# A change to a kernel

A Trainium2 kernel in raw Bass. Each change is traced through the code before it is run; then its result is given, and at the end why.

## The inputs

The reference program's inputs, by name, type and shape:

~~~text
x: float32 [32, 128, 256]
ctx_512: float32 [32, 128, 128]
L0_attn_in_proj_w: float32 [1024, 256]
L0_attn_conv_w: float32 [512, 1, 4]
L0_attn_conv_b: float32 [512]
L0_attn_x_proj_w: float32 [32, 512]
L0_attn_dt_proj_w: float32 [512, 16]
L0_attn_dt_proj_b: float32 [512]
L0_attn_D_param: float32 [512]
L0_attn_out_proj_w: float32 [256, 512]
L0_xattn_Wq: float32 [256, 256]
L0_xattn_bq: float32 [256]
L0_xattn_Wk: float32 [128, 256]
L0_xattn_bk: float32 [256]
L0_xattn_Wv: float32 [128, 256]
L0_xattn_bv: float32 [256]
L0_ffn_centroids: float32 [8, 256]
L0_ffn_ln_g: float32 [8, 256]
L0_ffn_ln_b: float32 [8, 256]
L0_ffn_w1: float32 [8, 1024, 256]
L0_ffn_b1: float32 [8, 1024]
L0_ffn_w2: float32 [8, 256, 1024]
L0_ffn_b2: float32 [8, 256]
~~~

## The kernel

This version passes the check below. Parts that the changes do not touch are left out, as marked.

~~~python
from contextlib import ExitStack
import concourse.bass as bass
from concourse import mybir
F32 = mybir.dt.float32
F32R = mybir.dt.float32r
I32 = mybir.dt.int32
ALU = mybir.AluOpType
ACT = mybir.ActivationFunctionType
X = mybir.AxisListType.X
P = 128
EPS = 1e-5
def decoder_program(nc, x, ctx, ctx_t, in_w_t, dt_w_t, dt_b, out_w_t, wq_t, wk_t, wv, bv, lane_w,
                    w1_t, w2_t, b2, out):
    NB, T, D = x.shape
    C = ctx.shape[2]
    DI = out_w_t.shape[0]
    NS = dt_w_t.shape[0]
    E, _, F = w1_t.shape
    assert T == P and C == P and NS <= 31
    KD, KI, KF = D // P, DI // P, F // P
    GB = 4
    G = NB // GB
    GT = GB * T
    TILES = NB
    SLOTS = TILES + E - 1
    RING = 4
    SP_ = 40
    assert SLOTS <= SP_ and G == 8 and E == G and KI == GB and SLOTS % RING == 3
    rows_dram = nc.dram_tensor("token_rows", (NB * T, 2 * D), F32, kind="Internal").ap()
    with ExitStack() as stack:
# ... lines 31 to 34 left out
        def split(ap, n):
            return ap.rearrange("p (n w) -> p n w", n=n)
        bank = [stack.enter_context(nc.psum_tensor(f"bank{i}", [P, 512], F32)) for i in range(8)]
        x_flat = sb("x_flat", NB * D)
        arena = sb("arena", 10240)
        x_res = split(x_flat[:, :], NB)
        ident = sb("ident", P)
        ones = sb("ones", P)
        before = sb("before", P)
# ... lines 44 to 61 left out
        affs = split(sb("affs", TILES * E)[:, :], TILES)
        def take(ap, spots):
            out_, at = {}, 0
            for name, n in spots:
                out_[name] = ap[:, at:at + n]
                at += n
            assert at <= ap.shape[1], (at, ap.shape)
            return out_
        lane_parts = [("conv_w", 4 * KI), ("conv_b", KI), ("d", KI), ("xp", KI * NS), ("bq", KD), ("bk", KD),
                      ("cent", KD * E), ("ln_g", KD * E), ("ln_b", KD * E), ("b1", E * KF)]
        lane_sb = sb("lane_sb", sum(n for _, n in lane_parts))
        L = take(lane_sb[:, :], lane_parts)
        conv_w_sb, conv_b_sb, d_sb, xpw_sb = split(L["conv_w"], KI), L["conv_b"], L["d"], split(L["xp"], KI)
        bq_sb, bk_sb, cent_sb = L["bq"], L["bk"], split(L["cent"], KD)
        WEIGHTS_AT = 98272
        class Placed:
            def __init__(self, at):
                self.at = at
            def __call__(self, name, n, dt=F32):
                t = nc.alloc_sbuf_tensor_at(name, [P, n], dt, offset=self.at)
                self.at += 4 * ((n + 7) // 8 * 8)
                return t[:, :]
        put = Placed(WEIGHTS_AT)
        w1_sb = put("w1_sb", E * KD * F)
        w2_sb = put("w2_sb", E * KF * D)
        weights_end = put.at
# ... lines 88 to 93 left out
        xnA = split(put("xnA", GB * D), GB)
# ... lines 95 to 98 left out
        uu, inw_raw = split(uu_flat, KI), split(uu_flat, KD)
        yv = split(put("yv", KI * GT), KI)
        sp = split(put("sp", GB * DI), GB)
        alpha_all = put("alpha_all", GT)
        diag = put("diag", GT)
        outw_sb = split(put("outw", KI * D), KI)
        assert put.at <= weights_end
        B = take(arena[:, :], [("row", GB * 2 * D), ("xlT", KD * GT), ("pr", GT), ("xn", GB * D), ("xnT", KD * GT),
                               ("q", GT), ("prT", GT), ("gT", GT), ("cT", GT), ("c", GT), ("xl", GB * D),
                               ("wk", KD * C), ("wqk", KD * C), ("wv", D), ("bv", D)])
        xnB, xlB = split(B["xn"], GB), split(B["xl"], GB)
        xnTB, xlTB = split(B["xnT"], KD), split(B["xlT"], KD)
        row = B["row"].rearrange("p (j h d) -> p j h d", j=GB, h=2)
# ... lines 112 to 126 stand in the diff
        routing_tmp = sb("routing_tmp", 3 * E)[:, :]
        iotas = sb("iotas", E + 2 * TILES + P + SP_)
        Im = take(iotas[:, :], [("e8", E), ("k128", TILES), ("lane", P), ("slot", SP_), ("tok", TILES)])
        gather_cols, scatter_cols = sb("gather_cols", RING, I32), sb("scatter_cols", 2, I32)
        gather_col = [gather_cols[:, k:k + 1] for k in range(RING)]
        scatter_col = [scatter_cols[:, k:k + 1] for k in range(2)]
        idx = sb("idx", 4 * TILES + 3 * SP_, I32)
        pos_i, hi_i, lo_i = (idx[:, k * TILES:(k + 1) * TILES] for k in range(3))
        gather_i, scatter_i, expert_i = (idx[:, 4 * TILES + k * SP_:4 * TILES + (k + 1) * SP_] for k in range(3))
        names = """ld_x0 ld_x1 ld_x ld_inw ld_lane ld_dt ld_outw ld_wb ld_ct ld_c ld_w1 ld_w2 ld_b2
            fills_set dt_zeroed ident_set consts_set neg_d_set dt_rowsum dt_rounded dt_split inw_hi_set inw_lo_set
            a_transposed a_xnT_hi a_xnT_lo a_x_done a_z_done a_first_tap a_taps a_xs a_gz
            a_xp_done a_b_hi a_b_lo a_dt_done a_abs a_exp a_ln a_twice_relu a_sp_sum a_exp_a a_exp_a1 a_alpha a_diag
            a_alpha_rows a_alpha_copied a_alpha_zeroed a_u a_scan a_y a_gated a_out_done a_resid
            b_prep b_prep_copied b_transposed b_xnT_ready b_q_done b_q_ready b_scores b_max b_top b_neg b_probs b_rcp
# ... lines 142 to 148 stand in the diff
        gath = [sem(f"d_gathered_{i}") for i in range(RING)]
        scat = [S[f"d_scattered_{i}"] for i in range(2)]
        def ln_stats(dve, which, g):
            stats, mv, var, _ = ln_tmp[which]
            s = lns[which]
            dve.nop(nofuse=True)
            for j in range(GB):
                nc.vector.bn_stats(stats[:, j, :], x_flat[:, bass.ds(g * (GB * D) + j * D, D)]).then_inc(s["stats"], 1)
            for j in range(GB):
                dve.wait_ge(s["stats"], GB * g + j + 1)
                dve.nop(nofuse=True)
                nc.vector.bn_aggr(mv[:, j, :], stats[:, j, :]).then_inc(s["aggr"], 1)
            dve.wait_ge(s["aggr"], GB * g + GB)
# ... lines 162 to 174 left out
        def x_tile(g, j):
            return x_flat[:, bass.ds(g * (GB * D) + j * D, D)]
        PEEL = 4
        LOOP = SLOTS // RING * RING
        block = stack.enter_context(nc.Block())
        @block.sync
        def _(sp_):
            xv = x.rearrange("b t d -> t b d")
            sp_.dma_start(x_res[:, 0:GB, :], xv[:, 0:GB, :]).then_inc(S["ld_x0"], 16)
            sp_.dma_start(lane_sb[:, :], lane_w).then_inc(S["ld_lane"], 16)
            sp_.wait_ge(S["dt_zeroed"], 1)
            for at in (0, 32, 64):
                sp_.dma_start(dtw_raw[at:at + NS, 0:DI], dt_w_t).then_inc(S["ld_dt"], 16)
                sp_.dma_start(dtw_raw[at + NS:at + NS + 1, 0:DI], dt_b.rearrange("(o n) -> o n", o=1)) \
                    .then_inc(S["ld_dt"], 16)
            sp_.dma_start(x_res[:, GB:2 * GB, :], xv[:, GB:2 * GB, :]).then_inc(S["ld_x1"], 16)
            sp_.dma_start(outw_sb, out_w_t.rearrange("(c p) n -> p c n", p=P)).then_inc(S["ld_outw"], 16)
            sp_.dma_start(x_res[:, 2 * GB:NB, :], xv[:, 2 * GB:NB, :]).then_inc(S["ld_x"], 16)
            sp_.dma_start(wq_sb, wq_t.rearrange("(k p) n -> p k n", p=P)).then_inc(S["ld_wb"], 16)
            sp_.dma_start(wk_sb, wk_t.rearrange("(k p) n -> p k n", p=P)).then_inc(S["ld_wb"], 16)
            sp_.dma_start(B["wv"], wv).then_inc(S["ld_wb"], 16)
            sp_.dma_start(B["bv"], bv.rearrange("(o n) -> o n", o=1).broadcast_to([P, D])).then_inc(S["ld_wb"], 16)
            ctv = ctx_t.rearrange("b c t -> c b t")
            cv = ctx.rearrange("b t c -> t b c")
            sp_.dma_start(split(cT_sb, GB), ctv[:, 0:GB, :]).then_inc(S["ld_ct"], 16)
            sp_.dma_start(c_sb, cv[:, 0:GB, :]).then_inc(S["ld_c"], 16)
            def expert_weights(e):
                sp_.dma_start(split(w1_sb[:, bass.ds(e * (KD * F), KD * F)], KD),
                              w1_t[bass.ds(e, 1)].rearrange("o (k p) f -> p (o k) f", p=P)).then_inc(S["ld_w1"], 16)
                sp_.dma_start(split(w2_sb[:, bass.ds(e * (KF * D), KF * D)], KF),
                              w2_t[bass.ds(e, 1)].rearrange("o (k p) d -> p (o k) d", p=P)).then_inc(S["ld_w2"], 16)
            def next_ct(g):
                sp_.wait_ge(S["b_scores"], g + 1)
                sp_.dma_start(split(cT_sb, GB), ctv[:, bass.ds((g + 1) * GB, GB), :]).then_inc(S["ld_ct"], 16)
            def next_c(g):
                sp_.wait_ge(S["b_g_done"], g + 1)
                sp_.dma_start(c_sb, cv[:, bass.ds((g + 1) * GB, GB), :]).then_inc(S["ld_c"], 16)
            def rows_out(g):
                sp_.wait_ge(S["b_xhat"], GB * g + GB)
                sp_.wait_ge(S["b_base"], GB * g + GB)
                sp_.dma_start(rows_dram.rearrange("(b t) w -> t b w", t=T)[:, bass.ds(g * GB, GB), :],
                              B["row"].rearrange("p (j w) -> p j w", j=GB)).then_inc(S["b_rows_out"], 16)
            next_ct(0)
            sp_.wait_ge(S["a_resid"], 2 * G)
            with sp_.Fori(0, G - 2) as g:
                next_ct(g + 1)
                next_c(g)
                expert_weights(g)
                rows_out(g)
            next_c(G - 2)
            expert_weights(G - 2)
            rows_out(G - 2)
# ... lines 227 to 232 stand in the diff
            nc.gpsimd.memset(dtw_raw, 0.0).then_inc(S["dt_zeroed"], 1)
            nc.gpsimd.memset(mhalf, -0.5).then_inc(S["fills_set"], 1)
            nc.gpsimd.memset(ones[:, :], 1.0).then_inc(S["fills_set"], 1)
            nc.gpsimd.memset(b_stack.bitcast(F32), 0.0).then_inc(S["fills_set"], 1)
            pool.wait_ge(S["fills_set"], 3)
            nc.gpsimd.affine_select(out=ident[:, :], in_=ones[:, :], compare_op=ALU.is_equal, fill=0.0, base=0,
                                    pattern=[[-1, P]], channel_multiplier=1).then_inc(S["ident_set"], 1)
            nc.gpsimd.affine_select(out=before[:, :], in_=ones[:, :], compare_op=ALU.is_gt, fill=0.0, base=0,
                                    pattern=[[1, P]], channel_multiplier=-1).then_inc(S["ident_set"], 1)
            nc.gpsimd.memset(b_stack[0:NS + 1, :].bitcast(F32), 1.0).then_inc(S["fills_set"], 1)
            pool.wait_ge(S["ident_set"], 2)
            pool.wait_ge(S["fills_set"], 4)
            nc.gpsimd.memset(b_stack[64:64 + NS + 1, :].bitcast(F32), 1.0).then_inc(S["fills_set"], 1)
            pool.wait_ge(S["fills_set"], 5)
            def gated(g, par):
                for c in range(KI):
                    pool.wait_ge(S["a_y"], KI * g + c + 1)
                    nc.gpsimd.tensor_tensor(yv[:, c, :], yv[:, c, :], gz[par][:, c, :], ALU.mult) \
# ... lines 251 to 253 left out
            for name, base, step, per_lane in (("e8", -E, 1, 0), ("k128", 0, P, 0), ("lane", 0, 1, 0),
                                               ("slot", 0, 1, 0), ("tok", 1, P, 1)):
                nc.gpsimd.iota(Im[name], pattern=[[step, Im[name].shape[1]]], base=base, channel_multiplier=per_lane,
# ... lines 257 to 259 left out
            with pool.Fori(0, (G - 4) // 2) as it:
                for k in range(2):
                    ln_rstd(pool, 0, 2 * it + k + 3)
                    gated(2 * it + k + 1, (k + 1) % 2)
# ... lines 264 to 273 left out
            def base_rows(g):
                if not isinstance(g, int) or g > 0:
# ... lines 276 to 296 left out
            with pool.Fori(1, G - 3) as i:
# ... lines 298 to 301 left out
            def gather(s, k, after=None):
                if after is not None:
                    pool.wait_ge(S["d_xT_done"], after + 1)
                    pool.nop(nofuse=True)
                nc.gpsimd.tensor_copy(gather_col[k], gather_i[:, bass.ds(s, 1)]).then_inc(S["d_gather_col"], 1)
                if after is not None:
                    pool.wait_ge(S["d_o_ready"], after + 1)
                pool.wait_ge(S["d_gather_col"], s + 1)
                pool.nop(nofuse=True)
                nc.gpsimd.indirect_dma_start(
                    out=slot_rows[:, k, :], out_offset=None, in_=rows_dram,
                    in_offset=bass.IndirectOffsetOnAxis(ap=gather_col[k], axis=0)).then_inc(gath[k], 16)
            def scatter(s, k):
                pool.wait_ge(S["d_o_ready"], s + 1)
                pool.nop(nofuse=True)
                nc.gpsimd.tensor_copy(scatter_col[k], scatter_i[:, bass.ds(s, 1)]).then_inc(S["d_scatter_col"], 1)
                pool.wait_ge(S["d_scatter_col"], s + 1)
                pool.nop(nofuse=True)
                nc.gpsimd.indirect_dma_start(
                    out=out.rearrange("b t d -> (b t) d"), in_=o_d[:, k, :], in_offset=None,
                    out_offset=bass.IndirectOffsetOnAxis(ap=scatter_col[k], axis=0),
# ... lines 323 to 325 left out
            pool.wait_ge(S["c_map"], 1)
            for s in range(RING):
                gather(s, s)
            pool.wait_ge(S["c_map"], 2)
            def serve(s, k, more=True):
                if more:
                    gather(s + RING, k, after=s)
                scatter(s, k % 2)
            with pool.Fori(0, LOOP // RING - 1) as it:
                for k in range(RING):
                    serve(RING * it + k, k)
            for s in range(LOOP - RING, SLOTS):
                serve(s, s % RING, s + RING < SLOTS)
            pool.wait_ge(scat[0], 16 * ((SLOTS + 1) // 2))
            pool.wait_ge(scat[1], 16 * (SLOTS // 2))
        @block.tensor
        def _(pe):
            matmul = nc.tensor.matmul
            def transpose_xn(g):
                pe.wait_ge(lns[0]["out"], GB * g + GB)
                for k in range(KD):
                    if not isinstance(g, int) or g > 0:
                        pe.wait_ge(S["a_gz"], KI * (g - 1) + k + 1)
                    for j in range(GB):
                        mm = nc.tensor.transpose(bank[k][:, j * P:(j + 1) * P], xnA[:, j, k * P:(k + 1) * P], ident[:, :])
                    mm.then_inc(S["a_transposed"], 1)
            def in_proj(g, c, first_col, to, done):
# ... lines 353 to 356 left out
                for k in range(KD):
                    pe.wait_ge(S["a_xnT_lo"], KD * g + k + 1)
                    mm = matmul(to, lhs[k], xnT_lo[:, k, :], start=False, stop=(k == KD - 1))
                mm.then_inc(done, 1)
            def x_part(g):
                for c in range(KI):
                    if not isinstance(g, int) or g > 0:
# ... lines 364 to 372 left out
            def x_proj(g, par):
                for c in range(KI):
                    pe.wait_ge(S["a_xs"], KI * g + c + 1)
                    mm = matmul(bank[6][0:NS, :], xpw_sb[:, c, :], xs[par][:, c, :], start=(c == 0), stop=(c == KI - 1))
                mm.then_inc(S["a_xp_done"], 1)
            def dt_proj(g):
# ... lines 379 to 385 left out
                for j in range(GB):
                    mm = matmul(bank[6][:, 2 * j:2 * j + 2], b_stack[:, j * P:(j + 1) * P], dtw_stack[:, DI:DI + 2],
                                start=True, stop=True)
                mm.then_inc(S["a_dt_done"], 1)
            def alpha_rows(g):
                for j in range(GB):
                    pe.wait_ge(S["a_diag"], GB * g + j + 1)
                    mm = matmul(bank[7][:, j * P:(j + 1) * P], ones[:, :], diag[:, j * P:(j + 1) * P],
                                start=True, stop=True)
                mm.then_inc(S["a_alpha_rows"], 1)
            def out_proj(g):
                pe.wait_ge(S["a_gated"], KI * g + KI)
                for j in range(GB):
                    for c in range(KI):
                        mm = matmul(bank[j // 2][:, (j % 2) * D:(j % 2) * D + D],
                                    yv[:, c, j * P:(j + 1) * P], outw_sb[:, c, :], start=(c == 0), stop=(c == KI - 1))
                    mm.then_inc(S["a_out_done"], 1)
            def step_a(g, par, has_prev=True, has_next=True):
                x_proj(g, par)
# ... lines 405 to 423 left out
            with pe.Fori(0, (G - 4) // 2) as it:
                for k in range(2):
                    step_a(2 * it + k + 1, (k + 1) % 2)
# ... lines 427 to 442 left out
            for e in range(KD):
                mm = matmul(bank[4][:, 2 * C + 4:2 * C + 5], bq_sb[:, e:e + 1].broadcast_to([P, P]),
                            bk_sb[:, e:e + 1], start=(e == 0), stop=(e == KD - 1))
            mm.then_inc(S["b_prep"], 1)
            def transpose_b(src, done):
                for k in range(KD):
                    for j in range(GB):
                        mm = nc.tensor.transpose(bank[k][:, j * P:(j + 1) * P], src[:, j, k * P:(k + 1) * P], ident[:, :])
                    mm.then_inc(done, 1)
# ... lines 452 to 454 left out
            def xl_t(n, n_xn):
                pe.wait_ge(lns[2]["out"], GB * n + GB)
                pe.wait_ge(S["b_xnT_ready"], KD * n_xn)
                transpose_b(xlB, S["b_xl_transposed"])
            def q_part(n):
                pe.wait_ge(S["b_xnT_ready"], KD * n + KD)
                for k in range(KD):
                    mm = matmul(bank[4][:, :], wqk[:, k, :], xnTB[:, k, :], start=(k == 0), stop=(k == KD - 1))
                mm.then_inc(S["b_q_done"], 1)
            def scores(n):
                pe.wait_ge(S["b_q_ready"], n + 1)
                pe.wait_ge(S["ld_ct"], 16 * n + 16)
                for j in range(GB):
                    mm = matmul(bank[5][:, j * P:(j + 1) * P], B["q"][:, j * P:(j + 1) * P],
                                cT_sb[:, j * P:(j + 1) * P], start=True, stop=True)
                mm.then_inc(S["b_scores"], 1)
            def probs_t(i):
                pe.wait_ge(S["b_probs"], GB * i + GB)
                for j in range(GB):
                    mm = nc.tensor.transpose(bank[6][:, j * P:(j + 1) * P], pr[:, j, :], ident[:, :])
                mm.then_inc(S["b_prT_done"], 1)
            def g_part(i, stages):
# ... lines 477 to 479 left out
                for j in range(GB):
                    mm = matmul(bank[7][:, j * P:(j + 1) * P], c_sb[:, j, :], B["prT"][:, j * P:(j + 1) * P],
                                start=True, stop=True)
                mm.then_inc(S["b_g_done"], 1)
            def v_part(i):
                pe.wait_ge(S["b_gT_ready"], i + 1)
                for j in range(GB):
                    if j % 2 == 0 and (not isinstance(i, int) or i > 0):
                        pe.wait_ge(S["b_x2"], GB * (i - 1) + j + 2)
                    matmul(bank[2 + j // 2][:, (j % 2) * D:(j % 2) * D + D], B["gT"][:, j * P:(j + 1) * P],
                           B["wv"], start=True, stop=True).then_inc(S["b_v_done"], 1)
            def stage(n, with_shift=True, with_aff=True):
                if with_shift:
                    pe.wait_ge(S["b_xnT_ready"], KD * n + KD)
                    for j in range(GB):
                        for k in range(KD):
                            mm = matmul(bank[7][:, GB * E + j:GB * E + j + 1], xnTB[:, k, j * P:(j + 1) * P],
                                        bk_proj[:, k:k + 1], start=(k == 0), stop=(k == KD - 1))
                if with_aff:
                    pe.wait_ge(S["b_xlT_ready"], KD * (n - 3) + KD)
                    for j in range(GB):
                        for k in range(KD):
                            mm = matmul(bank[7][:, j * E:(j + 1) * E], xlTB[:, k, j * P:(j + 1) * P],
                                        cent_sb[:, k, :], start=(k == 0), stop=(k == KD - 1))
                mm.then_inc(S["b_stage_done"], 1)
# ... lines 505 to 531 left out
            with pe.Fori(1, G - 3) as i:
                step_b(i)
            step_b(G - 3)
            step_b(G - 2, has_xn=False)
            step_b(G - 1, has_next=False, has_xn=False)
            pe.wait_ge(S["b_xlT_ready"], KD * (G - 1))
            xl_t(G - 1, G)
            pe.wait_ge(S["b_stage_copied"], G + 2)
            stage(G + 2, with_shift=False)
            pe.wait_ge(S["c_step"], 5)
            matmul(bank[0][:, 0:TILES * E], before[:, :], Rm["hot"], start=True, stop=True)
            matmul(bank[1][:, 0:TILES * E], ones[:, :], Rm["hot"], start=True, stop=True).then_inc(S["c_prefix"], 1)
            for j in range(TILES):
                pe.wait_ge(S["c_slots"], j // GB + 1)
                mm = matmul(bank[2][:, 0:2 * SP_], split(Cm["lo_hot"], TILES)[:, j, :],
                            split(Cm["hi_val"], TILES)[:, j, :], start=(j == 0), stop=(j == TILES - 1))
# ... lines 548 to 614 stand in the diff
            act.dma_start(inw_raw, in_w_t.rearrange("(k p) n -> p k n", p=P)).then_inc(S["ld_inw"], 16)
            def copy_xnT(g):
                for k in range(KD):
                    act.wait_ge(S["a_transposed"], KD * g + k + 1)
                    act_(xnT_hi[:, k, :], bank[k][:, :], ACT.Copy).then_inc(S["a_xnT_hi"], 1)
            def first_tap(g):
                for c in range(KI):
                    act.wait_ge(S["a_x_done"], KI * g + c + 1)
                    act_(xc[:, c, :], bank[2 + c][:, :], ACT.Identity, bias=conv_b_sb[:, c:c + 1],
                         scale=conv_w_sb[:, c, 3:4]).then_inc(S["a_first_tap"], 1)
            def silu_x(g, par):
                for c in range(KI):
                    act.wait_ge(S["a_taps"], 3 * KI * g + 2 * KI + c + 1)
                    act_(xs[par][:, c, :], xc[:, c, :], ACT.Silu).then_inc(S["a_xs"], 1)
            def silu_z(g, par):
                for c in range(KI):
                    act.wait_ge(S["a_z_done"], KI * g + c + 1)
                    act_(gz[par][:, c, :], bank[c][:, :], ACT.Silu).then_inc(S["a_gz"], 1)
            def copy_b(g):
                act.wait_ge(S["a_xp_done"], g + 1)
                act_(b_stack[0:NS, :], bank[6][0:NS, :], ACT.Copy).then_inc(S["a_b_hi"], 1)
                act.wait_ge(S["a_b_hi"], 2 * g + 1)
                act_(b_stack[64:64 + NS, :], b_stack[0:NS, :], ACT.Copy).then_inc(S["a_b_hi"], 1)
            def softplus_exp(g):
                for j in range(GB):
                    act.wait_ge(S["a_dt_done"], (GB + 1) * g + j + 1)
                    act_(sp[:, j, :], bank[2 + j][:, :], ACT.Abs, accum_out=abs_sum[:, j:j + 1]).then_inc(S["a_abs"], 1)
                for j in range(GB):
                    act.wait_ge(S["a_abs"], GB * g + j + 1)
                    act_(sp[:, j, :], sp[:, j, :], ACT.Exp, scale=-1.0).then_inc(S["a_exp"], 1)
            def softplus_ln(g):
                for j in range(GB):
                    act.wait_ge(S["a_exp"], GB * g + j + 1)
                    act_(sp[:, j, :], sp[:, j, :], ACT.Ln, bias=1.0, accum_out=ln_sum[:, j:j + 1]).then_inc(S["a_ln"], 1)
            def exp_alpha(g):
                act.wait_ge(S["a_sp_sum"], g + 1)
                act_(exp_a, sp_sum, ACT.Exp, scale=-1.0 / DI).then_inc(S["a_exp_a"], 1)
            def copy_alpha(g):
                act.wait_ge(S["a_alpha_rows"], g + 1)
                act_(alpha_all, bank[7][:, :], ACT.Copy).then_inc(S["a_alpha_copied"], 1)
            act.wait_ge(S["ld_inw"], 16)
            act_(inw_hi, inw_raw, ACT.Copy).then_inc(S["inw_hi_set"], 1)
# ... lines 657 to 662 left out
            def step_a(g, par, has_next=True):
# ... lines 664 to 672 left out
                if has_next:
                    silu_x(g + 1, 1 - par)
                    silu_z(g + 1, 1 - par)
            step_a(0, 0)
            with act.Fori(0, (G - 4) // 2) as it:
                for k in range(2):
                    step_a(2 * it + k + 1, (k + 1) % 2)
# ... lines 680 to 682 left out
            def normalise(n):
                act.wait_ge(S["b_nbias"], n + 1)
                if not isinstance(n, int) or n > 0:
                    act.wait_ge(S["b_transposed"], KD * n)
                for j in range(GB):
                    act_(xnB[:, j, :], x_tile(n, j), ACT.Identity, bias=att_nbias[:, j:j + 1],
                         scale=ln_tmp[1][3][:, j:j + 1]).then_inc(lns[1]["out"], 1)
            def copy_xn_t(n):
                for k in range(KD):
                    act.wait_ge(S["b_transposed"], KD * n + k + 1)
                    act_(xnTB[:, k, :], bank[k][:, :], ACT.Copy).then_inc(S["b_xnT_ready"], 1)
            def copy_xl_t(n):
                for k in range(KD):
                    act.wait_ge(S["b_xl_transposed"], KD * n + k + 1)
                    act_(xlTB[:, k, :], bank[k][:, :], ACT.Copy).then_inc(S["b_xlT_ready"], 1)
            def copy_q(n):
                act.wait_ge(S["b_q_done"], n + 1)
                act_(B["q"], bank[4][:, :], ACT.Identity, bias=q_bias).then_inc(S["b_q_ready"], 1)
            def exp_scores(n):
                act.wait_ge(S["b_neg"], n + 1)
                for j in range(GB):
                    act_(pr[:, j, :], bank[5][:, j * P:(j + 1) * P], ACT.Exp, bias=att_neg[:, j:j + 1],
                         accum_out=att_sum[:, j:j + 1]).then_inc(S["b_probs"], 1)
            def copy_prT(i):
                act.wait_ge(S["b_prT_done"], i + 1)
                act_(B["prT"], bank[6][:, :], ACT.Copy).then_inc(S["b_prT_ready"], 1)
            def copy_gT(i):
                act.wait_ge(S["b_g_done"], i + 1)
                act_(B["gT"], bank[7][:, :], ACT.Copy).then_inc(S["b_gT_ready"], 1)
            act.wait_ge(S["b_prep"], 1)
            act_(B["wqk"], bank[4][:, 0:KD * C], ACT.Copy)
            act_(bk_proj, bank[4][:, 2 * C + 2:2 * C + 2 + KD], ACT.Copy)
            act_(bq_bk, bank[4][:, 2 * C + 4:2 * C + 5], ACT.Copy)
            act_(q_bias, bank[4][:, 2 * C:2 * C + 1], ACT.Copy).then_inc(S["b_prep_copied"], 1)
# ... lines 717 to 731 left out
                    exp_scores(i + 1)
                if has_prev:
                    copy_xl_t(i - 1)
                if has_stats:
                    normalise(i + 3)
                if has_xn:
                    copy_q(i + 2)
            step_b(0, has_prev=False)
            with act.Fori(1, G - 3) as i:
                step_b(i)
            step_b(G - 3, has_stats=False)
            step_b(G - 2, has_xn=False, has_stats=False)
            step_b(G - 1, has_next=False, has_xn=False, has_stats=False)
# ... lines 745 to 779 stand in the diff
            v = nc.vector
            stt = nc.vector.scalar_tensor_tensor
            def ln_out(g):
                dve.wait_ge(lns[0]["rstd"], g + 1)
                ln_apply(dve, 0, g, ln_tmp[0][3], lambda j: x_tile(g, j), lambda j: xnA[:, j, :], lns[0]["out"])
            def xnT_rest(g):
                for k in range(KD):
                    dve.wait_ge(S["a_xnT_hi"], KD * g + k + 1)
                    v.tensor_tensor(xnT_lo[:, k, :], bank[k][:, :], xnT_hi[:, k, :], ALU.subtract) \
                        .then_inc(S["a_xnT_lo"], 1)
            def b_rest(g):
                dve.wait_ge(S["a_b_hi"], 2 * g + 1)
                v.tensor_tensor(b_stack[32:32 + NS, :], bank[6][0:NS, :], b_stack[0:NS, :], ALU.subtract) \
# ... lines 793 to 802 left out
            def alphas(g):
# ... lines 804 to 813 left out
                for j in range(GB):
                    v.tensor_scalar(diag[:, j * P:(j + 1) * P], ident[:, :], alpha[:, j:j + 1], None,
# ... lines 816 to 819 left out
            def y_chunk(g, par, c):
                dve.wait_ge(S["a_scan"], KI * g + c + 1)
                stt(yv[:, c, :], uu[:, c, :], neg_d[:, c:c + 1], xs[par][:, c, :], ALU.mult, ALU.add) \
                    .then_inc(S["a_y"], 1)
            def recurrence(g, par):
                dve.wait_ge(S["a_alpha_copied"], g + 1)
                v.memset(split(alpha_all, GB)[:, :, 0:1], 0.0).then_inc(S["a_alpha_zeroed"], 1)
                for c in range(KI):
                    stt(uu[:, c, :], bank[7][:, :], 1.0, xs[par][:, c, :], ALU.subtract, ALU.mult).then_inc(S["a_u"], 1)
# ... lines 829 to 831 left out
                y_chunk(g, par, 0)
                scan_chunk(g, 2)
                y_chunk(g, par, 1)
                scan_chunk(g, 3)
            def resid(g):
                for half in range(2):
                    dve.wait_ge(S["a_out_done"], GB * g + 2 * half + 2)
                    dst = x_flat[:, bass.ds(g * (GB * D) + half * 2 * D, 2 * D)]
                    v.tensor_tensor(dst, bank[half][:, :], dst, ALU.add).then_inc(S["a_resid"], 1)
# ... lines 841 to 867 left out
            def step_a(g, par, has_prev=True, has_next=True, stats=0):
                b_rest(g)
                if has_prev:
                    y_chunk(g - 1, 1 - par, 2)
                    y_chunk(g - 1, 1 - par, 3)
# ... lines 873 to 886 left out
                recurrence(g, par)
            step_a(0, 0, has_prev=False)
            with dve.Fori(0, (G - 4) // 2) as it:
                for k in range(2):
                    step_a(2 * it + k + 1, (k + 1) % 2)
# ... lines 892 to 911 left out
            def add_attn(i):
                dve.wait_ge(S["b_rcp"], i + 1)
                dve.wait_ge(S["b_xbv"], GB * i + GB)
                for j in range(GB):
                    dve.wait_ge(S["b_v_done"], GB * i + 2 * (j // 2) + 2)
                    stt(x_tile(i, j), bank[2 + j // 2][:, (j % 2) * D:(j % 2) * D + D], att_rcp[:, j:j + 1],
                        x_tile(i, j), ALU.mult, ALU.add).then_inc(S["b_x2"], 1)
            def copy_stage(n, with_shift=True, with_aff=True):
                dve.wait_ge(S["b_stage_done"], n + 1)
                if with_shift:
                    if not isinstance(n, int) or n > 0:
                        dve.wait_ge(S["b_neg"], n)
                    ins = v.tensor_scalar(shift, bank[7][:, GB * E:GB * E + GB], bq_bk, None, ALU.add)
                if with_aff:
                    ins = v.tensor_copy(affs[:, bass.ds((n - 3) * GB, GB), :], split(bank[7][:, 0:GB * E], GB))
                ins.then_inc(S["b_stage_copied"], 1)
            def normalised_twice(i):
                rstd = ln_tmp[2][3]
                if not isinstance(i, int) or i > 0:
                    dve.wait_ge(S["b_xl_transposed"], KD * i)
# ... lines 932 to 934 left out
                if not isinstance(i, int) or i > 0:
# ... lines 936 to 963 left out
            with dve.Fori(1, G - 3) as i:
# ... lines 965 to 969 left out
            steps = [0]
            def step(ins):
                ins.then_inc(S["c_step"], 1)
                steps[0] += 1
                dve.wait_ge(S["c_step"], steps[0])
            hot, tot = split(Rm["hot"], TILES), split(Rm["tot"], TILES)
            def over_e(ap):
                return ap.rearrange("p (t o) -> p t o", o=1).broadcast_to([P, TILES, E])
            def over_t(ap, n=TILES):
# ... lines 979 to 982 left out
            step(v.tensor_reduce(Rm["max"], affs, X, ALU.max))
            step(v.tensor_tensor(split(Rm["eq"], TILES), affs, over_e(Rm["max"]), ALU.is_ge))
            step(v.tensor_tensor(split(Rm["cand"], TILES), split(Rm["eq"], TILES), over_t(Im["e8"]), ALU.mult))
            step(v.tensor_reduce(Rm["first"], split(Rm["cand"], TILES), X, ALU.min))
            step(v.tensor_tensor(hot, over_t(Im["e8"]), over_e(Rm["first"]), ALU.is_equal))
            dve.wait_ge(S["c_ealpha"], 1)
            step(v.tensor_scalar(Rm["ealpha"], Rm["ealpha"], 1.0, None, ALU.add))
            step(v.reciprocal(Rm["max"], Rm["ealpha"]))
            dve.wait_ge(S["c_prefix"], 1)
            step(v.tensor_copy(Rm["tot"], bank[1][:, 0:TILES * E]))
            cum = split(Rm["eq"], TILES)
            for e in range(E):
                ins = v.tensor_tensor_scan(cum[:, :, e], ones[:, 0:TILES], tot[:, :, e], 0.0, ALU.mult, ALU.add)
            step(ins)
            count = cum[:, TILES - 1, :]
            per_e = Rm["cand"].rearrange("p (e k) -> p e k", e=E)
            step(v.tensor_tensor(per_e, count.rearrange("p (e o) -> p e o", o=1).broadcast_to([P, E, TILES]),
                                 over_t(Im["k128"], E), ALU.is_gt))
            n_slots, ends, starts = (routing_tmp[:, k * E:(k + 1) * E] for k in range(3))
            step(v.tensor_reduce(n_slots, per_e, X, ALU.add))
            step(v.tensor_tensor_scan(ends, ones[:, 0:E], n_slots, 0.0, ALU.mult, ALU.add))
            step(v.tensor_tensor(starts, ends, n_slots, ALU.subtract))
            step(v.tensor_tensor(cum, cum, tot, ALU.subtract))
            step(v.tensor_tensor(Rm["eq"], Rm["eq"], bank[0][:, 0:TILES * E], ALU.add))
            step(stt(cum, over_t(starts), float(P), cum, ALU.mult, ALU.add))
            step(v.tensor_tensor(cum, cum, hot, ALU.mult))
            step(v.tensor_reduce(Rm["pos"], cum, X, ALU.add))
            step(v.tensor_copy(pos_i, Rm["pos"]))
            step(v.tensor_scalar(hi_i, pos_i, 7, None, ALU.logical_shift_right))
            step(v.tensor_copy(Rm["hi"], hi_i))
            step(stt(Rm["lo"], Rm["hi"], -float(P), Rm["pos"], ALU.mult, ALU.add))
            lo_hot, hi_hot = split(Cm["lo_hot"], TILES), split(Cm["hi_hot"], TILES)
            hi_val = split(Cm["hi_val"], TILES)
            def wide(ap, n):
                m = ap.shape[1]
                return ap.rearrange("p (t o) -> p t o", o=1).broadcast_to([P, m, n])
            step(v.tensor_tensor(hi_hot, wide(Rm["hi"], SP_), over_t(Im["slot"]), ALU.is_equal))
            step(v.tensor_tensor(hi_val[:, :, 0:SP_], hi_hot, wide(Im["tok"], SP_), ALU.mult))
            step(v.tensor_tensor(hi_val[:, :, SP_:2 * SP_], hi_hot, wide(Rm["max"], SP_), ALU.mult))
            for g in range(G):
                tiles = slice(g * GB, (g + 1) * GB)
                v.tensor_tensor(lo_hot[:, tiles], wide(Rm["lo"][:, tiles], P), over_t(Im["lane"], GB), ALU.is_equal) \
                    .then_inc(S["c_slots"], 1)
            ge = Rm["hot"].rearrange("p (s e) -> p s e", e=E)
            slot_e = Rm["tot"]
            for half, n in ((0, TILES), (TILES, SP_ - TILES)):
# ... lines 1029 to 1035 stand in the diff
            none = Rm["cand"][:, SP_:2 * SP_]
            step(v.tensor_copy(vmap, bank[2][:, 0:SP_]))
            step(v.tensor_copy(slot_alpha, bank[2][:, SP_:2 * SP_]))
# ... lines 1039 to 1044 stand in the diff
            def affine(s):
                e = load_e(s)
                dve.wait_ge(S["d_xT_done"], s + 1)
                if not isinstance(s, int) or s > 0:
                    dve.wait_ge(S["d_h_done"], 2 * s)
                for k in range(KD):
                    v.tensor_scalar(xT_d[:, k, :], bank[0][:, k * P:(k + 1) * P], lng_f[:, bass.ds(e + k * E, 1)],
# ... lines 1052 to 1062 stand in the diff
                dve.wait_ge(S["d_y_done"], s + 1)
                if not isinstance(s, int) or s > 1:
                    dve.wait_ge(scat[k], 16 * turn)
                v.tensor_tensor(o_d[:, k, :], bank[6][:, 0:D], Dm["b2"][:, bass.ds(e * D, D)], ALU.add).then_inc(S["d_yb"], 1)
# ... lines 1067 to 1092 stand in the diff
    from concourse.bass_utils import run_bass_kernel_spmd
    def t(name, axes=None):
        a = np.asarray(inputs[name])
        return np.ascontiguousarray(a if axes is None else np.transpose(a, axes))
    def lanes(a):
        return a.reshape(a.shape[0] // P, P, -1).transpose(1, 0, 2).reshape(P, -1)
    b1 = t("L0_ffn_b1")
    lane_w = np.concatenate([
        lanes(t("L0_attn_conv_w")), lanes(t("L0_attn_conv_b")), lanes(t("L0_attn_D_param")),
        lanes(t("L0_attn_x_proj_w", (1, 0))[:, :t("L0_attn_dt_proj_w").shape[1]]),
        lanes(t("L0_xattn_bq")), lanes(t("L0_xattn_bk")), lanes(t("L0_ffn_centroids", (1, 0))),
        lanes(t("L0_ffn_ln_g", (1, 0))), lanes(t("L0_ffn_ln_b", (1, 0))),
        b1.reshape(b1.shape[0], -1, P).transpose(2, 0, 1).reshape(P, -1)], axis=1)
# ... lines 1106 to 1123 left out
~~~

## The check

Each version is built for the chip and then run in the instruction-level simulator with its race detector on. The run must end, and the outputs must be finite and agree with the reference within bounds. A version can fail by a data race, a semaphore race, a deadlock, NaN or inf, wrong values, a read of memory that it has not written, or a refusal by the build. The simulator fills memory that was never written with NaN and refuses most reads of bytes that still belong to an earlier tile.

## Change 1, to the kernel above

~~~diff
--- before.py
+++ after.py
@@ -112,15 +112,16 @@
         pr = split(B["pr"], GB)
         cT_sb, c_sb = B["cT"], split(B["c"], GB)
         wq_sb, wk_sb, wqk = split(B["gT"], KD), split(B["wk"], KD), split(B["wqk"], KD)
-        Dm = take(arena[:, :], [("rows", RING * 2 * D), ("xT", KD * P), ("h", F), ("hT0", F), ("hT1", F),
+        Dm = take(arena[:, :], [("xT", KD * P), ("hT0", F), ("hT1", F), ("w1_0", KD * F), ("w1_1", KD * F),
                                 ("o", 2 * D), ("b2", E * D)])
         b2_sb = split(Dm["b2"], E)
-        slot_rows = split(Dm["rows"], RING)
+        slot_rows = split(x_flat[:, 0:RING * 2 * D], RING)
+        w1_now = [Dm["w1_0"], Dm["w1_1"]]
         xT_d = split(Dm["xT"], KD)
         hT_d = [split(Dm["hT0"], KF), split(Dm["hT1"], KF)]
         o_d = split(Dm["o"], 2)
         Cm = take(x_flat[:, :], [("lo_hot", TILES * P), ("hi_hot", TILES * SP_), ("hi_val", TILES * 2 * SP_)])
-        Rm = take(arena[:, 3584:5632], [("max", TILES), ("eq", TILES * E), ("cand", TILES * E), ("first", TILES),
+        Rm = take(arena[:, 8960:10240], [("max", TILES), ("eq", TILES * E), ("cand", TILES * E), ("first", TILES),
                              ("hot", TILES * E), ("tot", TILES * E), ("pos", TILES), ("hi", TILES),
                              ("lo", TILES), ("ealpha", TILES)])
         slot_alpha = sb("slot_alpha", SP_)[:, :]
@@ -142,7 +143,7 @@
             b_prT_done b_prT_ready b_g_done b_gT_ready b_v_done b_xbv b_x2 b_nbias b_xhat b_xl_transposed b_xlT_ready
             b_stage_done b_stage_copied b_base b_rows_out
             c_step c_ealpha c_prefix c_slots c_map
-            d_gather_col d_scatter_col d_xT_done d_xT_ready d_h_done d_h_copied d_hT_done d_hT_act d_hT_dve d_y_done d_yb
+            d_gather_col d_scatter_col d_xT_done d_xT_ready d_w1_copied d_h_done d_hT_act d_hT_dve d_y_done d_yb
             d_o_ready d_scattered_0 d_scattered_1""".split()
         S = {n: sem(n) for n in names}
         lns = [{k: sem(f"ln{i}_{k}") for k in ("stats", "aggr", "eps", "rstd", "out")} for i in range(3)]
@@ -227,6 +228,7 @@
             expert_weights(G - 1)
             rows_out(G - 1)
             sp_.wait_ge(S["b_rows_out"], 16 * G)
+            sp_.wait_ge(S["b_xl_transposed"], KD * G)
             sp_.dma_start(b2_sb, b2.rearrange("(o e) d -> o e d", o=1).broadcast_to([P, E, D])).then_inc(S["ld_b2"], 16)
         @block.gpsimd
         def _(pool):
@@ -548,67 +550,47 @@
             mm.then_inc(S["c_prefix"], 1)
             def xT(s, k, turn):
                 pe.wait_ge(gath[k], 16 * turn + 16)
-                if not isinstance(s, int) or s > 0:
-                    pe.wait_ge(S["d_xT_ready"], KD * s)
                 for d in range(KD):
                     mm = nc.tensor.transpose(bank[0][:, d * P:(d + 1) * P], slot_rows[:, k, d * P:(d + 1) * P], ident[:, :])
                 mm.then_inc(S["d_xT_done"], 1)
-            def hidden(s):
-                e = pe.value_load(expert_i[0:1, bass.ds(s, 1)], min_val=0, max_val=E - 1)
+            def hidden(s, par):
+                pe.wait_ge(S["d_w1_copied"], s + 1)
                 pe.wait_ge(S["d_xT_ready"], KD * s + KD)
                 for half in range(2):
-                    if not isinstance(s, int) or s > 0:
-                        pe.wait_ge(S["d_h_copied"], 2 * (s - 1) + half + 1)
-                    for k in range(KD):
-                        mm = matmul(bank[2 + half][:, :], xT_d[:, k, :],
-                                    w1_sb[:, bass.ds(e * (KD * F) + k * F + half * 512, 512)],
-                                    start=(k == 0), stop=(k == KD - 1))
+                    for f in range(KF // 2):
+                        at = (half * KF // 2 + f) * P
+                        for k in range(KD):
+                            mm = matmul(bank[2 + 2 * par + half][:, f * P:(f + 1) * P],
+                                        w1_now[par][:, k * F + at:k * F + at + P], xT_d[:, k, :],
+                                        start=(k == 0), stop=(k == KD - 1))
                     mm.then_inc(S["d_h_done"], 1)
-            def hidden_t(s):
-                for half in range(2):
-                    pe.wait_ge(S["d_h_copied"], 2 * s + half + 1)
-                    if not isinstance(s, int) or s > 0:
-                        pe.wait_ge(S["d_hT_act"] if half == 0 else S["d_hT_dve"], 4 * s)
-                    for f in range(4):
-                        kf = 4 * half + f
-                        mm = nc.tensor.transpose(bank[4 + half][:, f * P:(f + 1) * P], Dm["h"][:, kf * P:(kf + 1) * P], ident[:, :])
-                    mm.then_inc(S["d_hT_done"], 1)
-            def y_part(s, par, between=lambda: None):
+            def y_part(s, par):
                 e = pe.value_load(expert_i[0:1, bass.ds(s, 1)], min_val=0, max_val=E - 1)
                 if not isinstance(s, int) or s > 0:
                     pe.wait_ge(S["d_yb"], s)
                 for f in range(KF):
-                    if f == KF // 2:
-                        between()
                     pe.wait_ge(S["d_hT_act"] if f < 4 else S["d_hT_dve"], 4 * s + f % 4 + 1)
                     mm = matmul(bank[6][:, 0:D], hT_d[par][:, f, :], w2_sb[:, bass.ds(e * (KF * D) + f * D, D)],
                                 start=(f == 0), stop=(f == KF - 1))
                 mm.then_inc(S["d_y_done"], 1)
-            def slot(s, k, turn, ahead=3):
+            def slot(s, k, turn, ahead=2):
+                if ahead > 0:
+                    hidden(s + 1, (k + 1) % 2)
                 if ahead > 1:
-                    hidden(s + 2)
-                if ahead > 0:
-                    hidden_t(s + 1)
-                if ahead > 2:
-                    y_part(s, k % 2, lambda: xT(s + 3, (k + 3) % RING, turn))
-                else:
-                    y_part(s, k % 2)
+                    xT(s + 2, (k + 2) % RING, turn)
+                y_part(s, k % 2)
             pe.wait_ge(S["c_map"], 2)
-            pe.wait_ge(S["ld_w1"], 16 * E)
+            xT(0, 0, 0)
+            hidden(0, 0)
+            xT(1, 1, 0)
             pe.wait_ge(S["ld_w2"], 16 * E)
-            xT(0, 0, 0)
-            hidden(0)
-            xT(1, 1, 0)
-            hidden(1)
-            hidden_t(0)
-            xT(2, 2, 0)
             for s in range(PEEL):
-                slot(s, s, (s + 3) // RING)
-            with pe.Fori(0, (LOOP - PEEL - RING) // RING) as it:
+                slot(s, s, (s + 2) // RING)
+            with pe.Fori(0, (LOOP - PEEL) // RING) as it:
                 for k in range(RING):
-                    slot(RING * it + k + PEEL, k, it + 1 + (k + 3) // RING)
-            for s in range(LOOP - RING, SLOTS):
-                slot(s, s % RING, (s + 3) // RING, ahead=min(3, SLOTS - 1 - s))
+                    slot(RING * it + k + PEEL, k, it + 1 + (k + 2) // RING)
+            for s in range(LOOP, SLOTS):
+                slot(s, s % RING, (s + 2) // RING, ahead=min(2, SLOTS - 1 - s))
         @block.scalar
         def _(act):
             act_ = nc.scalar.activation
@@ -745,35 +727,32 @@
             copy_xl_t(G - 1)
             act.wait_ge(S["c_step"], 1)
             act_(Rm["ealpha"], Rm["max"], ACT.Exp, scale=-1.0).then_inc(S["c_ealpha"], 1)
-            def copy_h(s):
-                for half in range(2):
-                    if not isinstance(s, int) or s > 0:
-                        act.wait_ge(S["d_hT_done"], 2 * (s - 1) + half + 1)
-                    act.wait_ge(S["d_h_done"], 2 * s + half + 1)
-                    act_(Dm["h"][:, half * 512:(half + 1) * 512], bank[2 + half][:, :], ACT.Copy).then_inc(S["d_h_copied"], 1)
+            def copy_w1(s, par):
+                e = act.value_load(expert_i[0:1, bass.ds(s, 1)], min_val=0, max_val=E - 1)
+                if not isinstance(s, int) or s > 1:
+                    act.wait_ge(S["d_h_done"], 2 * (s - 2) + 2)
+                act_(w1_now[par], w1_sb[:, bass.ds(e * (KD * F), KD * F)], ACT.Copy).then_inc(S["d_w1_copied"], 1)
             def relu_lo(s, par):
                 e = act.value_load(expert_i[0:1, bass.ds(s, 1)], min_val=0, max_val=E - 1)
-                act.wait_ge(S["d_hT_done"], 2 * s + 1)
-                if not isinstance(s, int) or s > 1:
-                    act.wait_ge(S["d_y_done"], s - 1)
+                act.wait_ge(S["d_h_done"], 2 * s + 1)
                 for f in range(4):
-                    act_(hT_d[par][:, f, :], bank[4][:, f * P:(f + 1) * P], ACT.Relu,
-                         bias=L["b1"][:, bass.ds(e * KF + f, 1)]) \
-                        .then_inc(S["d_hT_act"], 1)
-            act.wait_ge(S["c_map"], 2)
-            copy_h(0)
+                    act_(hT_d[par][:, f, :], bank[2 + 2 * par][:, f * P:(f + 1) * P], ACT.Relu,
+                         bias=L["b1"][:, bass.ds(e * KF + f, 1)]).then_inc(S["d_hT_act"], 1)
+            act.wait_ge(S["ld_w1"], 16 * E)
+            act.wait_ge(S["c_map"], 1)
+            copy_w1(0, 0)
+            copy_w1(1, 1)
             relu_lo(0, 0)
-            copy_h(1)
             for s in range(PEEL):
-                copy_h(s + 2)
+                copy_w1(s + 2, s % 2)
                 relu_lo(s + 1, (s + 1) % 2)
             with act.Fori(0, (LOOP - PEEL) // 2) as it:
                 for k in range(2):
-                    copy_h(2 * it + k + PEEL + 2)
+                    copy_w1(2 * it + k + PEEL + 2, k)
                     relu_lo(2 * it + k + PEEL + 1, (k + 1) % 2)
             for s in range(LOOP, SLOTS - 1):
                 if s + 2 < SLOTS:
-                    copy_h(s + 2)
+                    copy_w1(s + 2, s % 2)
                 relu_lo(s + 1, (s + 1) % 2)
         @block.vector
         def _(dve):
@@ -1029,7 +1008,7 @@
                 step(v.tensor_tensor(ge[:, 0:n], Im["slot"][:, half:half + n].rearrange("p (s o) -> p s o", o=1)
                                      .broadcast_to([P, n, E]), over_t(ends, n), ALU.is_ge))
                 step(v.tensor_reduce(slot_e[:, half:half + n], ge[:, 0:n], X, ALU.add))
-            v.tensor_scalar(expert_i, slot_e[:, 0:SP_], float(E - 1), None, ALU.min)
+            step(v.tensor_scalar(expert_i, slot_e[:, 0:SP_], float(E - 1), None, ALU.min))
             dve.wait_ge(S["c_prefix"], 2)
             vmap = Rm["cand"][:, 0:SP_]
             v.tensor_scalar(gather_i, bank[2][:, 0:SP_], -1.0, 0.0, ALU.add, ALU.max).then_inc(S["c_map"], 1)
@@ -1039,6 +1018,7 @@
             step(v.tensor_scalar(none, vmap, 0.0, float(2 * NB * T), ALU.is_equal, ALU.mult))
             step(stt(none, vmap, -1.0, none, ALU.add, ALU.add))
             v.tensor_copy(scatter_i, none).then_inc(S["c_map"], 1)
+            dve.wait_ge(S["c_map"], 2)
             def load_e(s):
                 return dve.value_load(expert_i[0:1, bass.ds(s, 1)], min_val=0, max_val=E - 1)
             lng_f, lnb_f, b1_f = L["ln_g"], L["ln_b"], L["b1"]
@@ -1052,11 +1032,9 @@
                                     lnb_f[:, bass.ds(e + k * E, 1)], ALU.mult, ALU.add).then_inc(S["d_xT_ready"], 1)
             def relu_hi(s, par):
                 e = load_e(s)
-                dve.wait_ge(S["d_hT_done"], 2 * s + 2)
-                if not isinstance(s, int) or s > 1:
-                    dve.wait_ge(S["d_y_done"], s - 1)
+                dve.wait_ge(S["d_h_done"], 2 * s + 2)
                 for f in range(4, 8):
-                    v.tensor_scalar(hT_d[par][:, f, :], bank[5][:, (f - 4) * P:(f - 3) * P],
+                    v.tensor_scalar(hT_d[par][:, f, :], bank[3 + 2 * par][:, (f - 4) * P:(f - 3) * P],
                                     b1_f[:, bass.ds(e * KF + f, 1)], 0.0, ALU.add, ALU.max).then_inc(S["d_hT_dve"], 1)
             def finish(s, place, k, turn):
                 e = load_e(s)
@@ -1067,26 +1045,23 @@
                 dve.wait_ge(S["d_yb"], s + 1)
                 stt(o_d[:, k, :], o_d[:, k, :], slot_alpha[:, bass.ds(s, 1)], slot_rows[:, place, D:2 * D],
                     ALU.mult, ALU.add).then_inc(S["d_o_ready"], 1)
-            def slot(s, k, turn, ahead=3):
+            def slot(s, k, turn, ahead=2):
                 if ahead > 0:
                     relu_hi(s + 1, (k + 1) % 2)
-                if ahead > 2:
-                    affine(s + 3)
+                if ahead > 1:
+                    affine(s + 2)
                 finish(s, k, k % 2, turn)
-            dve.wait_ge(S["c_map"], 2)
-            dve.wait_ge(S["c_step"], steps[0])
             dve.wait_ge(S["ld_b2"], 16)
             affine(0)
             affine(1)
             relu_hi(0, 0)
-            affine(2)
             for s in range(PEEL):
                 slot(s, s, s // 2)
-            with dve.Fori(0, (LOOP - PEEL - RING) // RING) as it:
+            with dve.Fori(0, (LOOP - PEEL) // RING) as it:
                 for k in range(RING):
                     slot(RING * it + k + PEEL, k, 2 * it + 2 + k // 2)
-            for s in range(LOOP - RING, SLOTS):
-                slot(s, s % RING, s // 2, ahead=min(3, SLOTS - 1 - s))
+            for s in range(LOOP, SLOTS):
+                slot(s, s % RING, s // 2, ahead=min(2, SLOTS - 1 - s))
 def kernel(**inputs):
     import numpy as np
     import concourse.bacc as bacc
~~~

### Trace

1. Hunks in order.
- Arena map `Dm`: rows and h leave, `w1_0` and `w1_1` arrive, `slot_rows` moves to `x_flat[:, 0:2048]`, and `Rm` moves to arena 8960:10240.
- Names: `d_h_copied` and `d_hT_done` go, `d_w1_copied` arrives.
- Sync: an added wait `b_xl_transposed >= KD * G` before the b2 load.
- PE: `xT` loses its wait. `hidden(s, par)` writes the transposed product into banks 2+2*par and 3+2*par. `hidden_t` goes. Lookahead is 2 and the loop is longer.
- ACT: `copy_h` becomes `copy_w1`, and `relu_lo` loses its `d_y_done` wait.
- DVE: the `expert_i` write becomes a `step`, the `c_map` wait moves up, `relu_hi` reads bank 3+2*par, and lookahead is 2.

2. Sizes. `D` = 256 (two fit a bank), `KD` = 2, `F` = 1024, `KF` = 8, `E` = 8, `TILES` = 32, `SLOTS` = 39, `LOOP` = 36. `Dm`: xT 0-256, hT0 to 1280, hT1 to 2304, w1_0 to 4352, w1_1 to 6400, o to 6912, b2 to 8960. `Rm` needs 32+256+256+32+256+256+4*32 = 1216 of 1280 and starts where b2 ends. `Cm` is 7936 of 8192. All `take` asserts hold.

3. What does the new `Rm` overlay? In `B`: xl 8192-9216, wk to 9472, wqk to 9728, wv to 9984, bv to 10240. The first `Rm` write reads `affs`, whose last part comes through `copy_stage(G + 2)` on `b_stage_done`. PE issues that stage after `xl_t(G - 1)`, and the Trainium skill's TensorE page says matmuls complete in program order, so reads of xl, wqk and wv are over. The bv additions were waited for by `add_attn` on `b_xbv`. The body of `base_rows` is left out; nothing printed shows it reading xl late.

4. b2 load into 6912-8960 covers parts of gT, cT, c and xl. `b_rows_out >= 128` follows `b_xhat` and `b_base` of 32, after the last v_part. xl is read by `transpose_b(xlB, S["b_xl_transposed"])`, two increments per group, eight groups: 16 = `KD * G`. The target is reachable, and `xl_t(7)` does not depend on `ld_b2`. Closed by the added wait.

5. Can a gather overwrite live `x_flat`? Columns 0-2048 are `lo_hot` tiles 0-15. The pool waits `c_map >= 1`; DVE raises that after `dve.wait_ge(S["c_prefix"], 2)`, the completion of the last matmul reading `lo_hot`. Reuse of a ring place waits for `d_xT_done >= s+1` and `d_o_ready >= s+1`, covering both readers of `slot_rows`. The order of `rows_dram` writes against the first gather rests on lines left out and not altered.

6. xT, hT0 and part of hT1 now overlay `row` (0-2048), which a DMA reads. `affine(0)` runs after `ld_b2 >= 16`, issued after `b_rows_out >= 128`. ACT writes hT0 only after `d_h_done`, hence after `d_xT_ready` from that affine. Ordered.

7. `copy_w1(0, 0)` and `copy_w1(1, 1)` overwrite part of xlT, pr, xn, xnT, q and part of prT. ACT waits `ld_w1 >= 128` and `c_map >= 1`. The latter follows PE's `c_prefix` 2, after every PE read of those buffers. DVE's `Rm` is no longer there. Is `expert_i` ready at `c_map` 1? The `step(...)` around its write makes DVE wait for completion before `gather_i` is issued. Yes.

8. w1_now reuse. `copy_w1(s)` waits `d_h_done >= 2 * (s - 2) + 2`: for s=2, 2, so hidden(0) is complete. Hidden(s) waits `d_w1_copied >= s + 1`. ACT trips: prologue 0, 1; peel 2-5; loop 2*it+k+6 for 16 trips gives 6-37 with parity k; tail 38. That is 39 copies. `relu_lo` goes 0, 1-4, 5-36, 37, 38, with parity right throughout.

9. Product shape. `w1_now[par][:, k * F + at:...+P]` is stationary, `xT_d[:, k, :]` moving: output is [feature, token], what `hT_d` needs. `half * KF // 2 + f` gives 0-3, then 4-7. Both are fp32 SBUF operands, output 128 columns. Four groups in a bank run one after another; a later start clears bits, not data, by the PSUM page, and no closed group is added to again. The bias column `e * KF + f` is per feature, now per partition.

10. Who protects banks 2-5 with `d_h_copied` gone? Hidden(s) reuses hidden(s-2)'s banks. PE order is hidden(s-1), xT(s), y_part(s-2), hidden(s). y_part(s-2) waits `d_hT_act` and `d_hT_dve` up to 4*(s-2)+4, so both relus have finished reading. For s=2, both reach 4 before hidden(2). Initial bank 2 holds the slot map, and PE waits `c_map >= 2`, after the copy of `slot_alpha`. Meanwhile ACT reads bank 2 or 4 and DVE 3 or 5, with the opposite parity under PE. Half 0 being read while half 1 is written uses different banks.

11. hT_d overwritten while y_part(s-2) reads it? relu_lo(s) waits `d_h_done >= 2s+1`, from a matmul issued after y_part(s-2). In-order completion closes this; relu_hi has 2s+2.

12. Bank 0 without the removed wait: before xT(s+2), PE executes hidden(s+1), which waits `d_xT_ready >= 2s+4`, all of affine(s+1). Before xT(1), hidden(0) waits 2. `xT_d` reuse: affine(s) waits `d_h_done >= 2s`, hidden(s-1) complete. Closed.

13. Deadlock? DVE: affine 0, affine 1 (needs xT(1) and hidden(0)), relu_hi 0, then slot 0: relu_hi 1 (hidden(1)), affine 2 (xT(2)), finish 0 (y_part(0)). PE: xT0, hidden0, xT1, slot 0: hidden1, xT2, y0; slot 1: hidden2, xT3, y1 (needs `d_yb` 1); slot 2: hidden3, xT4. xT4 needs gather 4, which needs `d_o_ready` 1 from finish 0. finish 0 needs only y0, and finish 2 needs scatter 0. Every edge points backwards.

14. Counts. PE loop s=4..35: turn `it + 1 + (k + 2) // 4` equals (s+2)//4; at it=7, k=3, s=35, it is 9, place 1, gather 37, the tenth there. Tail s=36: gather 38, `gath[2] >= 160`, the tenth; s=37 hidden 38 only; s=38 none. DVE turn `2 * it + 2 + k // 2` equals s//2. Affine ends at 38, relu_hi at 38, finish at 38. PE no longer waits `ld_w1` but reads only the ACT copy; `ld_w2 >= 128` precedes the first y_part.

15. Weighing: no fault follows from the printed lines. The riskiest new access is hidden(s) overwriting the banks that the relus of s-2 read, with its own wait removed; the `d_hT_act` and `d_hT_dve` waits in y_part(s-2) close it. The residual risk is in the unseen `base_rows` body and the moved overlays. The forecast is a pass.

Verdict before the run: it passes the check (chance of passing: 88 in 100).

### Result

The version passed the check.

## Why change 1 passed

A near version failed with a data race:

~~~text
RaceCondition: Single-core race (core 0)
WRITE(arena) without proper synchronization with prior op READ(arena) which is PE instruction #1101, but this WRITE is only synchronized with PE instructions through #1100. The current op is SDMA packets on HWDGE queue of SP (qSPDynamicHW) engines 0,1,2,3,4,5,6,7,8,9,10,11,12,13,14,15 (#55 on engine 0).
Prior Instruction I-2137 :  PE Matmult wait:S[b_xnT_ready]>=16 out=[dt.float32@bank0_set:[[512, 128], [1, 128]]] in=[dt.float32@ident_set:[[128, 128], [1, 128]], dt.float32@arena_set+8192:[[10240, 128], [1, 128]]] start_tensor_calc=True stop_tensor_calc=True is_transpose=True tile_size=(128, 128) tile_position=(0, 0) 
[cut]
~~~

From that version to this one:

~~~diff
--- before.py
+++ after.py
@@ -122,5 +122,5 @@
         o_d = split(Dm["o"], 2)
         Cm = take(x_flat[:, :], [("lo_hot", TILES * P), ("hi_hot", TILES * SP_), ("hi_val", TILES * 2 * SP_)])
-        Rm = take(arena[:, 3584:5632], [("max", TILES), ("eq", TILES * E), ("cand", TILES * E), ("first", TILES),
+        Rm = take(arena[:, 8960:10240], [("max", TILES), ("eq", TILES * E), ("cand", TILES * E), ("first", TILES),
                              ("hot", TILES * E), ("tot", TILES * E), ("pos", TILES), ("hi", TILES),
                              ("lo", TILES), ("ealpha", TILES)])
@@ -229,4 +229,5 @@
             rows_out(G - 1)
             sp_.wait_ge(S["b_rows_out"], 16 * G)
+            sp_.wait_ge(S["b_xl_transposed"], KD * G)
             sp_.dma_start(b2_sb, b2.rearrange("(o e) d -> o e d", o=1).broadcast_to([P, E, D])).then_inc(S["ld_b2"], 16)
         @block.gpsimd
~~~

The weakest place is the b2 load. In the new `Dm` map b2 occupies arena columns 6912 to 8960, while `xl` occupies 8192 to 9216, so the load overwrites 768 columns of `xl`. The old map put b2 at 5888 to 7936, clear of `xl`; that placement protected the passing kernel.

`b_rows_out` reaching 128 proves that the last rows left. It does not prove that PE finished `xl_t(G - 1, G)`. The added `sp_.wait_ge(S["b_xl_transposed"], KD * G)` asks for 16, which the last transposes raise.

The near version lacks that wait. Its message names an SP DMA write to `arena` and a PE transpose reading `arena_set+8192` with `wait:S[b_xnT_ready]>=16`. That is the first transpose of `xl_t(G - 1, G)`, which waits for `KD * n_xn` = 16. The DMA was ordered only through #1100, and the read is #1101. The deciding rule comes from the code and message: the DMA's issuer must wait for the last reader.

The near version also kept `Rm` at 3584, under `w1_0` and `w1_1`. `vmap` would sit at 3872 to 3912, and DVE uses it after `c_map` 1, when ACT may start `copy_w1(0, 0)`. That is likely a second race, not run; moving `Rm` to 8960 removes it.

On a chip. No chip run of this version is shown, and a pass in the simulator leaves that open.

The trace in hindsight. Step 4 decided it: it found the b2 load over `xl` and closed it with the added wait, the very pair that the near run reports. Steps 3 and 7 closed the move of `Rm`. Step 15 ranks reuse of banks 2 to 5 as the riskiest access; the near run points at step 4 instead, though the bank argument holds on recount.

Steps 3, 4 and 5 rest partly on left-out lines: the `base_rows` body, the `xl_t` calls in the body of `step_b` that give seven of the eight groups, and whatever orders the first gather after the `rows_dram` writes, which are themselves printed in `rows_out`. The pass settles those doubts for the simulator only.

To carry over. When a remap of a shared arena moves a DMA destination, list every old buffer under the new range and check that the issuing queue waits for the last reader of each, because a semaphore for one buffer need not cover its neighbour.
